# A change to a kernel

A Trainium2 kernel in raw Bass for eight cores. Each change is traced through the code before it is run; then its result is given, and at the end why.

## The inputs

From the reference program:

~~~python
kernel_name = 'mk_adj_resnorm_d1_adj_r2_9a4e15'
_drawn_inputs = setup_inputs
def setup_inputs(seed: int=0):
    np.random.seed(seed)
    _w = jnp.asarray
    def _rec_inputs():
        import jax
        import jax.numpy as jnp
        _gk = jax.random.key(seed)
        x = 7.22e-05 + 1 * jax.random.normal(jax.random.fold_in(_gk, 1), (128, 128, 512), jnp.float32)
        _a = jax.random.bernoulli(jax.random.fold_in(_gk, 2), 0.03125, (128, 128, 128))
        _a = jnp.logical_or(_a, jnp.eye(128, dtype=bool))
        adj = _a.astype(jnp.int32)
        return (x, adj)
    x, adj = _rec_inputs()
    def _L0_gnn_setup():
        import jax, jax.numpy as jnp
        import numpy as np
        import math
        D_MODEL = 512
        N_HEADS = 16
        D_HEAD = D_MODEL // N_HEADS
        B, S = (4, 1024)
        key = jax.random.key(seed)
        ks = jax.random.split(key, 10)
        x = jax.random.normal(ks[0], (B, S, D_MODEL), dtype=jnp.float32)
        mask = jax.random.randint(ks[1], (B, S, S), 0, 2, dtype=jnp.int32)
        eye = jnp.eye(S, dtype=jnp.int32)[None]
        mask = jnp.maximum(mask, eye)
        std = 1.0 / math.sqrt(D_MODEL)
        Wq = jax.random.normal(ks[2], (D_MODEL, D_MODEL), dtype=jnp.float32) * std
        Wk = jax.random.normal(ks[3], (D_MODEL, D_MODEL), dtype=jnp.float32) * std
        Wv = jax.random.normal(ks[4], (D_MODEL, D_MODEL), dtype=jnp.float32) * std
        Wo = jax.random.normal(ks[5], (D_MODEL, D_MODEL), dtype=jnp.float32) * std
        bq = jnp.zeros((D_MODEL,), dtype=jnp.float32)
        bk = jnp.zeros((D_MODEL,), dtype=jnp.float32)
        bv = jnp.zeros((D_MODEL,), dtype=jnp.float32)
        bo = jnp.zeros((D_MODEL,), dtype=jnp.float32)
        return {'x': x, 'mask': mask, 'Wq': Wq, 'bq': bq, 'Wk': Wk, 'bk': bk, 'Wv': Wv, 'bv': bv, 'Wo': Wo, 'bo': bo}
    _L0_gnn_all = _L0_gnn_setup()
    _L0_gnn_in = {k: v for k, v in _L0_gnn_all.items() if k in ('Wq', 'bq', 'Wk', 'bk', 'Wv', 'bv', 'Wo', 'bo')}
    del _L0_gnn_all
    return {'x': x, 'adj': adj, 'L0_gnn_Wq': _L0_gnn_in['Wq'], 'L0_gnn_bq': _L0_gnn_in['bq'], 'L0_gnn_Wk': _L0_gnn_in['Wk'], 'L0_gnn_bk': _L0_gnn_in['bk'], 'L0_gnn_Wv': _L0_gnn_in['Wv'], 'L0_gnn_bv': _L0_gnn_in['bv'], 'L0_gnn_Wo': _L0_gnn_in['Wo'], 'L0_gnn_bo': _L0_gnn_in['bo']}
def setup_inputs(seed=0):
    import zlib
    import numpy as np
    out = dict(_drawn_inputs(seed))
    spreads = {'L0_gnn_bq': (0.0, 0.1),
     'L0_gnn_bk': (0.0, 0.1),
     'L0_gnn_bv': (0.0, 0.1),
     'L0_gnn_bo': (0.0, 0.1)}
    factors = {}
    for name, (base, spread) in spreads.items():
        noise = np.random.default_rng([zlib.crc32(name.encode()), seed]).standard_normal(out[name].shape)
        drawn = base * np.exp(spread * noise) if base else spread * noise
        out[name] = jnp.asarray(drawn.astype(out[name].dtype))
    for name, factor in factors.items():
        out[name] = (out[name] * factor).astype(out[name].dtype)
    return out
~~~

## The kernel

This version passes the check below.

~~~python
from contextlib import ExitStack
import concourse.bass as bass
import numpy as np
from concourse import mybir
ALU = mybir.AluOpType
ACT = mybir.ActivationFunctionType
F32 = mybir.dt.float32
F32R = mybir.dt.float32r
I32 = mybir.dt.int32
AX_X = mybir.AxisListType.X
NCORES = 8
P = 128
GB = 4
DH = 32
MASKED = -3.0e38
EPS = 1e-5
def gnn_attention(nc, xT, x, adj, Wk, Wq, Wv, Wo, bkqv, bo, out):
    NB, S, D = x.shape
    KC = D // P
    H = D // DH
    HC = H // KC
    TOK = GB * S
    NG = NB // GB
    SCALE = float(DH) ** -0.5
    assert S == P and KC == GB == HC == 4 and NB % GB == 0 and NG >= 2 and NG % 2 == 0
    NU = NG * KC
    K, Q, V, O = range(4)
    A, B = range(2)
    ROW_SLOTS = 6
    V_SLOTS = 7
    OT_SLOTS = 6
    LAST = NU - 1
    FINAL = NB - GB
    WARM_UP = 10
    with ExitStack() as ctx:
        def sb(name, shape, dt=F32):
            return ctx.enter_context(nc.sbuf_tensor(name, shape, dt))
        def bank(name, shape):
            return ctx.enter_context(nc.psum_tensor(name, shape, F32))
        def sem(name):
            return ctx.enter_context(nc.semaphore(name))
        w_hi = [sb(f"w{w}_hi", [P, KC, D], F32R) for w in "kqvo"]
        w_lo = [sb(f"w{w}_lo", [P, KC, D], F32R) for w in "kqvo"]
        x_raw = sb("x_raw", [P, 2, TOK])
        w_raw = sb("w_raw", [P, D])
        xT_hi = [sb(f"xT_hi{i}", [P, KC, TOK], F32R) for i in range(2)]
        xT_lo = [sb(f"xT_lo{i}", [P, KC, TOK], F32R) for i in range(2)]
        k_all = sb("k_all", [P, 2, TOK])
        q_all = sb("q_all", [P, 2, TOK])
        v = sb("v", [P, V_SLOTS, D])
        probs = [sb(f"probs{i}", [P, H, S]) for i in range(2)]
        probsT = sb("probsT", [P, H, S])
        oT_hi = sb("oT_hi", [P, OT_SLOTS, TOK], F32R)
        oT_lo = sb("oT_lo", [P, OT_SLOTS, TOK], F32R)
        rows = sb("rows", [P, ROW_SLOTS, D])
        adj_in = sb("adj_in", [P, GB, S], I32)
        mask_add = sb("mask_add", [P, 2, GB, S])
        ident = sb("ident", [P, P])
        bias_cols = sb("bias_cols", [P, 3 * KC])
        bo_all = sb("bo_all", [P, D])
        neg_max = sb("neg_max", [P, 2, H])
        exp_sum = sb("exp_sum", [P, 2, H])
        inv_sum = sb("inv_sum", [P, 2, H])
        moments = sb("moments", [P, GB, 6])
        mean_var = sb("mean_var", [P, GB, 2])
        var_eps = sb("var_eps", [P, GB])
        rstd = sb("rstd", [P, GB])
        minus_half = sb("minus_half", [P, 1])
        eps = sb("eps", [P, 1])
        scores = bank("scores", [P, HC, GB * S])
        pT_bank = [bank(f"pT_bank{i}", [P, HC * S]) for i in range(2)]
        kq_bank = bank("kq_bank", [P, TOK])
        oy_bank = bank("oy_bank", [P, TOK])
        x_loaded = [[sem(f"x{i}_loaded{c}") for c in range(KC)] for i in range(2)]
        w_loaded = [[sem(f"w{w}_loaded{i}") for i in range(KC)] for w in "kqvo"]
        biases_loaded, bo_loaded = sem("biases_loaded"), sem("bo_loaded")
        adj_loaded = [sem(f"adj_loaded{i}") for i in range(GB)]
        rows_loaded = [sem(f"rows_loaded{i}") for i in range(ROW_SLOTS)]
        rows_stored = [sem(f"rows_stored{i}") for i in range(ROW_SLOTS)]
        cleared, ident_ready = sem("cleared"), sem("ident_ready")
        w_hi_ready = [sem(f"w{w}_hi_ready") for w in "kqvo"]
        w_lo_ready = [sem(f"w{w}_lo_ready") for w in "kqvo"]
        xT_hi_ready = sem("xT_hi_ready")
        xT_lo_first, xT_lo_ready = sem("xT_lo_first"), sem("xT_lo_ready")
        k_done, k_ready = sem("k_done"), sem("k_ready")
        q_done, q_ready = sem("q_done"), sem("q_ready")
        scores_done, masked, max_ready = sem("scores_done"), sem("masked"), sem("max_ready")
        exp_ready, inv_ready, probs_ready = sem("exp_ready"), sem("inv_ready"), sem("probs_ready")
        pT_done, pT_ready = sem("pT_done"), sem("pT_ready")
        mask_ready, v_done, v_ready = sem("mask_ready"), sem("v_done"), sem("v_ready")
        o_done, o_hi_ready, o_lo_ready = sem("o_done"), sem("o_hi_ready"), sem("o_lo_ready")
        y_done, bo_added, y_added = sem("y_done"), sem("bo_added"), sem("y_added")
        moments_ready, mean_ready = sem("moments_ready"), sem("mean_ready")
        var_ready, rstd_ready, normed = sem("var_ready"), sem("rstd_ready"), sem("normed")
        def w_staged(w, i):
            if w == V:
                return probs[1][:, HC * i:HC * (i + 1), :].rearrange("p h k -> p (h k)")
            if w < V and i < 2:
                return probs[0][:, HC * (2 * i + w):HC * (2 * i + w + 1), :].rearrange("p h k -> p (h k)")
            if w < V:
                return rows[:, GB, :] if (w, i) == (Q, 3) else v[:, GB + 2 * (i - 2) + w, :]
            return (rows[:, GB + 1, :], x_raw[:, 0, :], x_raw[:, 1, :], w_raw[:])[i]
        def bias(w, c):
            return bias_cols[:, KC * w + c:KC * w + c + 1]
        def x_staged(g, c):
            if g == 0:
                return probsT[:, HC * c:HC * (c + 1), :].rearrange("p h q -> p (h q)")
            return rows[:, c, :] if g == 1 else x_raw[:, c % 2, :]
        def v_batch(u, slot):
            r = u % KC
            if u < 2:
                b = 2 * u + slot
            elif r == 3:
                b = u + 2 + slot
            elif (r, slot) in ((0, A), (2, B)):
                b = u + 3 - r // 2
            else:
                return None
            return b if b < NB else None
        def o_batch(u, slot):
            r = u % KC
            if u >= KC and (r == 1 or (r, slot) in ((0, B), (2, A))):
                return u - 4 + (r == 2 or (r, slot) == (1, B))
            return None
        def o_batches(u):
            return [o_batch(u, slot) for slot in (A, B) if o_batch(u, slot) is not None]
        def o_bank(b, slot=None):
            if b < FINAL:
                return pT_bank[slot][:]
            return kq_bank[:] if b == FINAL else scores[:, b - FINAL - 1, :]
        def oT_cells(u):
            return oT_hi[:, u % OT_SLOTS, :], oT_lo[:, u % OT_SLOTS, :]
        def ot_bank(half):
            return scores[:, HC - 1, :] if half == 1 else oy_bank[:]
        def ot_cols(half):
            return slice(0, TOK) if half is None else slice(half * TOK // 2, (half + 1) * TOK // 2)
        def qk_bank(u, which):
            return oy_bank if (u, which) == (0, Q) else kq_bank
        def row_slot(b):
            return b % ROW_SLOTS
        def row_uses(b):
            return b // ROW_SLOTS + 1
        def row_cells(b):
            return rows[:, row_slot(b), :]
        def heads(i):
            return slice(HC * i, HC * (i + 1))
        def upto(eng, semaphore, count):
            if count > 0:
                eng.wait_ge(semaphore, count)
        def splits_x(u):
            g, r = u // KC + 1, u % KC
            if not 2 <= g < NG or r > 1:
                return []
            return [(g, 2 * r), (g, 2 * r + 1)]
        block = ctx.enter_context(nc.Block())
        @block.sync
        def _(sp):
            def load_x(g, c):
                if g == 2 and c < 2:
                    sp.wait_ge(w_lo_ready[O], c + 2)
                elif g >= 2:
                    sp.wait_ge(xT_lo_ready, KC * (g - 1) + c - 1)
                sp.dma_start(x_staged(g, c), xT[g, c]).then_inc(x_loaded[g % 2][c], 16)
            def load_weight(w, dram, i):
                sp.dma_start(w_staged(w, i), dram[i]).then_inc(w_loaded[w][i], 16)
            def load_adj(b):
                upto(sp, mask_ready, b - GB + 1)
                sp.dma_start(adj_in[:, b % GB, :], adj[b]).then_inc(adj_loaded[b % GB], 16)
            def load_rows(b):
                if b < GB:
                    sp.wait_ge(xT_lo_ready, b + 1)
                elif b < ROW_SLOTS:
                    sp.wait_ge(*((w_lo_ready[Q], KC) if b == GB else (w_lo_ready[O], 1)))
                upto(sp, rows_stored[row_slot(b)], 16 * (row_uses(b) - 1))
                sp.dma_start(row_cells(b), x[b]).then_inc(rows_loaded[row_slot(b)], 16)
            def store(b):
                sp.wait_ge(normed, b + 1)
                sp.dma_start(out[b], row_cells(b)).then_inc(rows_stored[row_slot(b)], 16)
            load_weight(K, Wk, 0)
            load_x(0, 0)
            load_weight(Q, Wq, 0)
            for c in range(1, KC):
                load_x(0, c)
            load_weight(K, Wk, 1)
            load_weight(Q, Wq, 1)
            sp.dma_start(bias_cols[:], bkqv).then_inc(biases_loaded, 16)
            for b in range(GB):
                load_adj(b)
            for i in range(KC):
                load_weight(V, Wv, i)
            load_weight(K, Wk, 2)
            load_weight(Q, Wq, 2)
            for c in range(KC):
                load_x(1, c)
            load_weight(K, Wk, 3)
            load_weight(Q, Wq, 3)
            for i in range(KC):
                load_weight(O, Wo, i)
            for b in range(GB, 2 * GB):
                load_adj(b)
            sp.dma_start(bo_all[:], bo.partition_broadcast(P)).then_inc(bo_loaded, 16)
            for b in range(GB):
                load_rows(b)
            load_x(2, 0)
            load_x(2, 1)
            for u in range(3, NU):
                if u >= KC and u + 4 < NB:
                    load_adj(u + 4)
                for b in o_batches(u - 1):
                    store(b)
                for g, c in splits_x(u):
                    if c < 2:
                        load_x(g, c + 2)
                    elif g + 1 < NG:
                        load_x(g + 1, c - 2)
                if u + 1 < NB:
                    load_rows(u + 1)
            for b in range(FINAL, NB):
                store(b)
            for slot in range(ROW_SLOTS):
                sp.wait_ge(rows_stored[slot], 16 * len(range(slot, NB, ROW_SLOTS)))
        @block.gpsimd
        def _(pool):
            def w_low(w, i):
                pool.wait_ge(w_hi_ready[w], i + 1)
                nc.gpsimd.tensor_tensor(w_lo[w][:, i, :], w_staged(w, i), w_hi[w][:, i, :].bitcast(F32),
                                        ALU.subtract).then_inc(w_lo_ready[w], 1)
            def xT_low(g, c):
                pool.wait_ge(xT_hi_ready, KC * g + c + 1)
                nc.gpsimd.tensor_tensor(xT_lo[g % 2][:, c, :], x_staged(g, c),
                                        xT_hi[g % 2][:, c, :].bitcast(F32),
                                        ALU.subtract).then_inc(xT_lo_ready, 1)
            def mask(b):
                g, i = divmod(b, GB)
                pool.wait_ge(adj_loaded[i], 16 * (g + 1))
                upto(pool, masked, KC * KC * (g - 1))
                nc.gpsimd.tensor_scalar(mask_add[:, g % 2, i, :], adj_in[:, i, :], 0.0, MASKED,
                                        ALU.is_equal, ALU.mult).then_inc(mask_ready, 1)
            def add_bo(b):
                if b == 0:
                    pool.wait_ge(bo_loaded, 16)
                pool.wait_ge(rows_loaded[row_slot(b)], 16 * row_uses(b))
                nc.gpsimd.tensor_tensor(row_cells(b), row_cells(b), bo_all[:],
                                        ALU.add).then_inc(bo_added, 1)
            def inverse_deviation(b):
                cell = slice(b % GB, b % GB + 1)
                pool.wait_ge(mean_ready, b + 1)
                nc.gpsimd.tensor_tensor(var_eps[:, cell], mean_var[:, b % GB, 1:2], eps[:],
                                        ALU.add).then_inc(var_ready, 1)
                pool.wait_ge(var_ready, b + 1)
                nc.gpsimd.tensor_tensor(rstd[:, cell], var_eps[:, cell], minus_half[:],
                                        ALU.pow).then_inc(rstd_ready, 1)
            nc.gpsimd.memset(ident[:], 0.0).then_inc(cleared, 1)
            pool.wait_ge(cleared, 1)
            nc.gpsimd.affine_select(out=ident[:], in_=ident[:], compare_op=ALU.not_equal, fill=1.0, base=0,
                                    pattern=[[-1, P]], channel_multiplier=1).then_inc(ident_ready, 1)
            nc.gpsimd.memset(minus_half[:], -0.5).then_inc(cleared, 1)
            nc.gpsimd.memset(eps[:], EPS).then_inc(cleared, 1)
            for b in range(GB):
                mask(b)
            pool.wait_ge(cleared, 3)
            for c in range(KC):
                xT_low(1, c)
            w_low(K, 3)
            mask(GB)
            mask(GB + 1)
            for u in range(2, NU):
                for b in o_batches(u - 1):
                    inverse_deviation(b)
                if u == 2:
                    mask(GB + 2)
                    mask(GB + 3)
                    for i in range(KC):
                        w_low(O, i)
                if u == 3:
                    for b in range(GB):
                        add_bo(b)
                if u >= KC and u + 4 < NB:
                    mask(u + 4)
                for g, c in splits_x(u):
                    xT_low(g, c)
                if 3 <= u < NU - 1:
                    add_bo(u + 1)
            for b in range(FINAL, NB):
                inverse_deviation(b)
        @block.scalar
        def _(act):
            def w_high(w, i):
                act.wait_ge(w_loaded[w][i], 16)
                nc.scalar.activation(w_hi[w][:, i, :], w_staged(w, i), ACT.Copy).then_inc(w_hi_ready[w], 1)
            def xT_high(g, c):
                act.wait_ge(x_loaded[g % 2][c], 16 * (g // 2 + 1))
                upto(act, q_done, KC * (g - 1))
                nc.scalar.activation(xT_hi[g % 2][:, c, :], x_staged(g, c), ACT.Copy).then_inc(xT_hi_ready, 1)
            def k_out(u):
                c = u % KC
                act.wait_ge(k_done, u + 1)
                upto(act, scores_done, u - 1)
                nc.scalar.activation(k_all[:, u % 2, :], kq_bank[:],
                                     ACT.Identity, bias=bias(K, c)).then_inc(k_ready, 1)
            def exps(u, i):
                two = u % 2
                act.wait_ge(max_ready, GB * u + i + 1)
                for h in range(HC * i, HC * (i + 1)):
                    last = nc.scalar.activation(probs[two][:, h, :], probs[two][:, h, :], ACT.Exp,
                                                bias=neg_max[:, two, h:h + 1],
                                                accum_out=exp_sum[:, two, h:h + 1])
                last.then_inc(exp_ready, 1)
            def probsT_out(u, i):
                act.wait_ge(pT_done, GB * u + i + 1)
                if u == 0:
                    act.wait_ge(xT_lo_first, KC)
                upto(act, o_done, u)
                nc.scalar.activation(probsT[:, heads(i), :].rearrange("p h q -> p (h q)"), pT_bank[i % 2][:],
                                     ACT.Copy).then_inc(pT_ready, 1)
            def oT_high(u, half=None):
                cols = ot_cols(half)
                act.wait_ge(o_done, u + 1 + (half or 0))
                upto(act, y_done, GB * ((u - OT_SLOTS) // KC + 1))
                nc.scalar.activation(oT_cells(u)[0][:, cols], ot_bank(half)[:, cols], ACT.Identity,
                                     bias=bias(V, u % KC)).then_inc(o_hi_ready, 1)
            w_high(K, 0)
            xT_high(0, 0)
            w_high(Q, 0)
            for c in range(1, KC):
                xT_high(0, c)
            w_high(K, 1)
            w_high(Q, 1)
            act.wait_ge(biases_loaded, 16)
            k_out(0)
            w_high(V, 0)
            w_high(V, 1)
            w_high(V, 2)
            k_out(1)
            w_high(V, 3)
            w_high(K, 2)
            w_high(Q, 2)
            exps(0, 0)
            exps(0, 1)
            xT_high(1, 0)
            exps(0, 2)
            xT_high(1, 1)
            exps(0, 3)
            xT_high(1, 2)
            xT_high(1, 3)
            k_out(2)
            for i in range(GB):
                probsT_out(0, i)
            w_high(K, 3)
            exps(1, 0)
            exps(1, 1)
            w_high(Q, 3)
            exps(1, 2)
            exps(1, 3)
            k_out(3)
            oT_high(0)
            for u in range(2, LAST):
                for g, c in splits_x(u):
                    xT_high(g, c)
                if u > 2:
                    k_out(u + 1)
                for i in range(GB):
                    probsT_out(u - 1, i)
                exps(u, 0)
                exps(u, 1)
                oT_high(u - 1)
                exps(u, 2)
                exps(u, 3)
                if u == 2:
                    for i in range(KC):
                        w_high(O, i)
            probsT_out(LAST - 1, 0)
            probsT_out(LAST - 1, 1)
            exps(LAST, 0)
            probsT_out(LAST - 1, 2)
            probsT_out(LAST - 1, 3)
            exps(LAST, 1)
            oT_high(LAST - 1)
            exps(LAST, 2)
            exps(LAST, 3)
            for i in range(GB):
                probsT_out(LAST, i)
            oT_high(LAST, 0)
            oT_high(LAST, 1)
        @block.vector
        def _(dve):
            def w_low(w, i):
                dve.wait_ge(w_hi_ready[w], i + 1)
                nc.vector.tensor_tensor(w_lo[w][:, i, :], w_staged(w, i), w_hi[w][:, i, :].bitcast(F32),
                                        ALU.subtract).then_inc(w_lo_ready[w], 1)
            def xT_low(g, c):
                dve.wait_ge(xT_hi_ready, KC * g + c + 1)
                nc.vector.tensor_tensor(xT_lo[g % 2][:, c, :], x_staged(g, c),
                                        xT_hi[g % 2][:, c, :].bitcast(F32),
                                        ALU.subtract).then_inc(xT_lo_first, 1)
            def q_out(u):
                c = u % KC
                dve.wait_ge(q_done, u + 1)
                upto(dve, scores_done, u - 1)
                nc.vector.tensor_scalar(q_all[:, u % 2, :], qk_bank(u, Q)[:], bias(Q, c), SCALE,
                                        ALU.add, ALU.mult).then_inc(q_ready, 1)
            def masked_scores(u, i):
                g = u // KC
                if u % KC == 0:
                    dve.wait_ge(mask_ready, GB * g + i + 1)
                dve.wait_ge(scores_done, u + 1)
                if (u, i) == (0, 0):
                    dve.wait_ge(w_lo_ready[K], 2)
                    dve.wait_ge(w_lo_ready[Q], 2)
                if (u, i) == (1, 0):
                    dve.wait_ge(w_lo_ready[V], KC)
                upto(dve, pT_done, GB * (u - 2) + i + 1)
                nc.vector.tensor_tensor(probs[u % 2][:, heads(i), :],
                                        scores[:, :, i * S:(i + 1) * S],
                                        mask_add[:, g % 2, i, :].unsqueeze(1).broadcast_to([P, HC, S]),
                                        ALU.add).then_inc(masked, 1)
            def maxima(u, i):
                two = u % 2
                dve.wait_ge(masked, GB * u + i + 1)
                nc.vector.tensor_reduce(neg_max[:, two, heads(i)], probs[two][:, heads(i), :], axis=AX_X,
                                        op=ALU.max, negate=True).then_inc(max_ready, 1)
            def masked_maxima(u, i):
                masked_scores(u, i)
                masked_scores(u, i + 1)
                maxima(u, i)
                maxima(u, i + 1)
            def normalise(u, i):
                two = u % 2
                dve.wait_ge(exp_ready, GB * u + i + 1)
                nc.vector.reciprocal(inv_sum[:, two, heads(i)], exp_sum[:, two, heads(i)]).then_inc(inv_ready, 1)
                dve.wait_ge(inv_ready, GB * u + i + 1)
                nc.vector.tensor_tensor(probs[two][:, heads(i), :], probs[two][:, heads(i), :],
                                        inv_sum[:, two, heads(i)].unsqueeze(2).broadcast_to([P, HC, S]),
                                        ALU.mult).then_inc(probs_ready, 1)
            def oT_low(u, half=None):
                cols = ot_cols(half)
                dve.wait_ge(o_hi_ready, u + 1 + (half or 0))
                hi, lo = oT_cells(u)
                nc.vector.scalar_tensor_tensor(lo[:, cols], ot_bank(half)[:, cols], bias(V, u % KC),
                                               hi[:, cols].bitcast(F32), ALU.add,
                                               ALU.subtract).then_inc(o_lo_ready, 1)
            def v_out(b, slot):
                dve.wait_ge(v_done, b + 1)
                upto(dve, o_done, KC * ((b - V_SLOTS) // GB + 1))
                if b in (GB, GB + 2):
                    dve.wait_ge(w_lo_ready[K], 3 + (b - GB) // 2)
                if b == GB + 1:
                    dve.wait_ge(w_lo_ready[Q], 3)
                nc.vector.tensor_copy(v[:, b % V_SLOTS, :], pT_bank[slot][:]).then_inc(v_ready, 1)
            def residual(b, slot=None):
                dve.wait_ge(y_done, b + 1)
                dve.wait_ge(bo_added, b + 1)
                nc.vector.tensor_tensor(row_cells(b), o_bank(b, slot), row_cells(b),
                                        ALU.add).then_inc(y_added, 1)
            def moments_of(b):
                dve.wait_ge(y_added, b + 1)
                nc.vector.bn_stats(moments[:, b % GB, :], row_cells(b)).then_inc(moments_ready, 1)
            def mean_and_variance(b):
                dve.wait_ge(moments_ready, b + 1)
                nc.vector.bn_aggr(mean_var[:, b % GB, :], moments[:, b % GB, :]).then_inc(mean_ready, 1)
            def result(b):
                cell = b % GB
                dve.wait_ge(rstd_ready, b + 1)
                nc.vector.tensor_scalar(row_cells(b), row_cells(b), mean_var[:, cell, 0:1],
                                        rstd[:, cell:cell + 1], ALU.subtract, ALU.mult).then_inc(normed, 1)
            def evict(u, slot):
                if v_batch(u, slot) is not None:
                    v_out(v_batch(u, slot), slot)
                if o_batch(u, slot) is not None:
                    residual(o_batch(u, slot), slot)
            w_low(K, 0)
            xT_low(0, 0)
            w_low(Q, 0)
            for c in range(1, KC):
                xT_low(0, c)
            w_low(K, 1)
            w_low(Q, 1)
            dve.wait_ge(biases_loaded, 16)
            q_out(0)
            for i in range(KC):
                w_low(V, i)
            masked_maxima(0, 0)
            masked_maxima(0, 2)
            w_low(K, 2)
            q_out(1)
            normalise(0, 0)
            evict(0, A)
            normalise(0, 1)
            w_low(Q, 2)
            normalise(0, 2)
            evict(0, B)
            normalise(0, 3)
            masked_maxima(1, 0)
            masked_maxima(1, 2)
            q_out(2)
            normalise(1, 0)
            evict(1, A)
            normalise(1, 1)
            w_low(Q, 3)
            normalise(1, 2)
            evict(1, B)
            normalise(1, 3)
            oT_low(0)
            for u in range(2, LAST):
                if u > 2:
                    evict(u - 1, B)
                for b in o_batches(u - 1):
                    moments_of(b)
                    mean_and_variance(b)
                for b in o_batches(u - 1):
                    result(b)
                masked_maxima(u, 0)
                masked_maxima(u, 2)
                q_out(u + 1)
                oT_low(u - 1)
                normalise(u, 0)
                normalise(u, 1)
                evict(u, A)
                if u < LAST - 1:
                    normalise(u, 2)
                    normalise(u, 3)
            masked_maxima(LAST, 0)
            normalise(LAST - 1, 2)
            normalise(LAST - 1, 3)
            masked_maxima(LAST, 2)
            oT_low(LAST - 1)
            moments_of(FINAL - 1)
            mean_and_variance(FINAL - 1)
            normalise(LAST, 0)
            normalise(LAST, 1)
            result(FINAL - 1)
            normalise(LAST, 2)
            normalise(LAST, 3)
            oT_low(LAST, 0)
            oT_low(LAST, 1)
            for b in range(FINAL, NB):
                residual(b)
                moments_of(b)
                mean_and_variance(b)
                if b > FINAL:
                    result(b - 1)
            result(NB - 1)
        @block.tensor
        def _(pe):
            def three_passes(dst, left, right, ready=None, chunks=range(KC)):
                for c in chunks:
                    if ready is not None:
                        ready(c)
                    for a, b in ((0, 0), (0, 1), (1, 0)):
                        last = nc.tensor.matmul(dst, left[a](c), right[b](c), start=(c == 0 and a == b),
                                                stop=(c == KC - 1 and a == 1))
                return last
            def x_ready(g, c):
                if g == 0:
                    pe.wait_ge(xT_lo_first, c + 1)
                else:
                    pe.wait_ge(xT_lo_ready, KC * (g - 1) + c + 1)
            def project(u, which, done, chunks=range(KC)):
                g, m = divmod(u, KC)
                def ready(c):
                    if u < KC:
                        pe.wait_ge(w_lo_ready[which], m + 1)
                    x_ready(g, c)
                last = three_passes(qk_bank(u, which)[:],
                                    [lambda c: w_hi[which][:, m, P * c:P * (c + 1)],
                                     lambda c: w_lo[which][:, m, P * c:P * (c + 1)]],
                                    [lambda c: xT_hi[g % 2][:, c, :], lambda c: xT_lo[g % 2][:, c, :]],
                                    ready if m == 0 or g == 0 else None, chunks)
                if KC - 1 in chunks:
                    last.then_inc(done, 1)
            def k_of(u):
                if u == 1:
                    pe.wait_ge(k_ready, 1)
                elif u > 1:
                    pe.wait_ge(q_ready, u)
                project(u, K, k_done)
            def q_of(u):
                if u > 0:
                    pe.wait_ge(k_ready, u + 1)
                project(u, Q, q_done)
            def v_of(b, u, slot):
                g, cols = b // GB, slice(b % GB * S, (b % GB + 1) * S)
                upto(pe, pT_ready, GB * (u - 1) + 3 + slot)
                def ready(c):
                    if b == 0:
                        pe.wait_ge(w_lo_ready[V], c + 1)
                    x_ready(g, c)
                three_passes(pT_bank[slot][:],
                             [lambda c: xT_hi[g % 2][:, c, cols], lambda c: xT_lo[g % 2][:, c, cols]],
                             [lambda c: w_hi[V][:, c, :], lambda c: w_lo[V][:, c, :]],
                             ready if b % GB == 0 else None).then_inc(v_done, 1)
            def scores_of(u):
                pe.wait_ge(k_ready, u + 1)
                pe.wait_ge(q_ready, u + 1)
                upto(pe, masked, GB * u)
                for i in range(GB):
                    cols = slice(i * S, (i + 1) * S)
                    for j in range(HC):
                        head = slice(DH * j, DH * (j + 1))
                        last = nc.tensor.matmul(scores[:, j, cols], q_all[head, u % 2, cols], k_all[head, u % 2, cols],
                                                start=True, stop=True, tile_position=(DH * j, 0))
                last.then_inc(scores_done, 1)
            def probs_transposed(u, i):
                pe.wait_ge(probs_ready, GB * u + i + 1)
                if i >= 2:
                    pe.wait_ge(pT_ready, GB * u + i - 1)
                elif v_batch(u, i) is not None:
                    pe.wait_ge(v_ready, v_batch(u, i) + 1)
                elif o_batch(u, i) is not None:
                    pe.wait_ge(y_added, o_batch(u, i) + 1)
                else:
                    upto(pe, pT_ready, GB * (u - 1) + 3 + i)
                for j in range(HC):
                    last = nc.tensor.transpose(pT_bank[i % 2][:, j * S:(j + 1) * S],
                                               probs[u % 2][:, HC * i + j, :], ident[:])
                last.then_inc(pT_done, 1)
            def attention_out(u, half=None):
                g, c = divmod(u, KC)
                pe.wait_ge(v_ready, GB * (g + 1))
                if u == 0:
                    pe.wait_ge(q_ready, 1)
                else:
                    pe.wait_ge(o_lo_ready, u)
                for i in range(GB) if half is None else (2 * half, 2 * half + 1):
                    pe.wait_ge(pT_ready, GB * u + i + 1)
                    for j in range(HC):
                        h = HC * c + j
                        last = nc.tensor.matmul(ot_bank(half)[DH * j:DH * (j + 1), i * S:(i + 1) * S],
                                                v[:, (GB * g + i) % V_SLOTS, DH * h:DH * (h + 1)],
                                                probsT[:, HC * i + j, :],
                                                start=True, stop=True, tile_position=(0, DH * j))
                last.then_inc(o_done, 1)
            def output_projection(b, slot=None, chunks=range(KC)):
                g, cols = b // GB, slice(b % GB * S, (b % GB + 1) * S)
                def ready(c):
                    if b == 0:
                        pe.wait_ge(w_lo_ready[O], c + 1)
                    pe.wait_ge(o_lo_ready, KC * g + c + 1 + (b >= NB - GB // 2 and c == KC - 1))
                last = three_passes(o_bank(b, slot),
                                    [lambda c: oT_cells(KC * g + c)[0][:, cols],
                                     lambda c: oT_cells(KC * g + c)[1][:, cols]],
                                    [lambda c: w_hi[O][:, c, :], lambda c: w_lo[O][:, c, :]],
                                    ready if b % GB == 0 or b >= FINAL else None, chunks)
                if KC - 1 in chunks:
                    last.then_inc(y_done, 1)
            def fill(u, slot):
                if v_batch(u, slot) is not None:
                    v_of(v_batch(u, slot), u, slot)
                if o_batch(u, slot) is not None:
                    upto(pe, pT_ready, GB * (u - 1) + 3 + slot)
                    output_projection(o_batch(u, slot), slot)
            pe.wait_ge(ident_ready, 1)
            for _ in range(WARM_UP):
                nc.tensor.matmul(scores[:, 0, :P], ident[:], ident[:], start=True, stop=True)
            for c in range(KC):
                project(0, K, k_done, (c,))
                project(0, Q, q_done, (c,))
            k_of(1)
            scores_of(0)
            q_of(1)
            fill(0, A)
            fill(0, B)
            for u in range(1, LAST):
                k_of(u + 1)
                if u == 2:
                    attention_out(0)
                probs_transposed(u - 1, 0)
                probs_transposed(u - 1, 1)
                scores_of(u)
                probs_transposed(u - 1, 2)
                probs_transposed(u - 1, 3)
                q_of(u + 1)
                if u > 1:
                    attention_out(u - 1)
                fill(u, A)
                fill(u, B)
            scores_of(LAST)
            probs_transposed(LAST - 1, 0)
            probs_transposed(LAST - 1, 1)
            pe.wait_ge(q_ready, NU)
            output_projection(FINAL, None, (0, 1))
            probs_transposed(LAST - 1, 2)
            probs_transposed(LAST - 1, 3)
            attention_out(LAST - 1)
            pe.wait_ge(masked, GB * NU)
            for b in range(FINAL + 1, NB):
                output_projection(b, None, (0, 1))
            for b in range(FINAL, NB):
                output_projection(b, None, (2,))
            for i in range(GB):
                probs_transposed(LAST, i)
            attention_out(LAST, 0)
            attention_out(LAST, 1)
            for b in range(FINAL, NB):
                output_projection(b, None, (3,))
def kernel(x, adj, L0_gnn_Wq, L0_gnn_bq, L0_gnn_Wk, L0_gnn_bk, L0_gnn_Wv, L0_gnn_bv, L0_gnn_Wo, L0_gnn_bo):
    import concourse.bacc as bacc
    from concourse.bass_utils import run_bass_kernel_spmd
    x, adj = np.asarray(x), np.asarray(adj)
    NB, S, D = x.shape
    per_core, KC = NB // NCORES, D // P
    def column_blocks(w):
        return np.asarray(w).reshape(KC, P, KC, P).transpose(2, 1, 0, 3).reshape(KC, P, D)
    def row_chunks(w):
        return np.asarray(w).reshape(KC, P, D)
    def columns(b):
        return np.asarray(b).reshape(KC, P).T
    shared = {
        "Wk": column_blocks(L0_gnn_Wk), "Wq": column_blocks(L0_gnn_Wq),
        "Wv": row_chunks(L0_gnn_Wv), "Wo": row_chunks(L0_gnn_Wo),
        "bkqv": np.concatenate([columns(b) for b in (L0_gnn_bk, L0_gnn_bq, L0_gnn_bv)], axis=1),
        "bo": np.asarray(L0_gnn_bo),
    }
    maps = []
    for core in range(NCORES):
        own = slice(core * per_core, (core + 1) * per_core)
        xT = x[own].reshape(per_core // GB, GB * S, KC, P).transpose(0, 2, 3, 1)
        arrays = {"xT": xT, "x": x[own], "adj": adj[own], **shared}
        maps.append({name: np.ascontiguousarray(a) for name, a in arrays.items()})
    nc = bacc.Bacc("TRN2", target_bir_lowering=False, num_devices=1)
    args = [nc.dram_tensor(name, a.shape, mybir.dt.from_np(a.dtype), kind="ExternalInput").ap()
            for name, a in maps[0].items()]
    args.append(nc.dram_tensor("result", (per_core, S, D), F32, kind="ExternalOutput").ap())
    gnn_attention(nc, *args)
    r = run_bass_kernel_spmd(nc, maps, core_ids=list(range(NCORES)))
    return np.concatenate([r.results[c]["result"] for c in range(NCORES)], axis=0)
~~~

## The check

Each version is built for the chip and then run in the instruction-level simulator with its race detector on. The run must end, and the outputs must be finite and agree with the reference within bounds. A version can fail by a data race, a semaphore race, a deadlock, NaN or inf, wrong values, a read of memory that it has not written, or a refusal by the build. The simulator fills memory that was never written with NaN and refuses most reads of bytes that still belong to an earlier tile.

## Change 1, to the kernel above

~~~diff
--- before.py
+++ after.py
@@ -56,6 +56,7 @@
         adj_in = sb("adj_in", [P, GB, S], I32)
         mask_add = sb("mask_add", [P, 2, GB, S])
         ident = sb("ident", [P, P])
+        ident_r = sb("ident_r", [P, P], F32R)
         bias_cols = sb("bias_cols", [P, 3 * KC])
         bo_all = sb("bo_all", [P, D])
         neg_max = sb("neg_max", [P, 2, H])
@@ -65,6 +66,7 @@
         mean_var = sb("mean_var", [P, GB, 2])
         var_eps = sb("var_eps", [P, GB])
         rstd = sb("rstd", [P, GB])
+        shift = sb("shift", [P, GB])
         minus_half = sb("minus_half", [P, 1])
         eps = sb("eps", [P, 1])
         scores = bank("scores", [P, HC, GB * S])
@@ -92,6 +94,8 @@
         y_done, bo_added, y_added = sem("y_done"), sem("bo_added"), sem("y_added")
         moments_ready, mean_ready = sem("moments_ready"), sem("mean_ready")
         var_ready, rstd_ready, normed = sem("var_ready"), sem("rstd_ready"), sem("normed")
+        rows_hi_ready, rows_lo_ready = sem("rows_hi_ready"), sem("rows_lo_ready")
+        shift_ready, final_normed = sem("shift_ready"), sem("final_normed")
         def w_staged(w, i):
             if w == V:
                 return probs[1][:, HC * i:HC * (i + 1), :].rearrange("p h k -> p (h k)")
@@ -130,6 +134,8 @@
             return kq_bank[:] if b == FINAL else scores[:, b - FINAL - 1, :]
         def oT_cells(u):
             return oT_hi[:, u % OT_SLOTS, :], oT_lo[:, u % OT_SLOTS, :]
+        def row_parts(b):
+            return xT_hi[NG % 2][:, b - FINAL, :], xT_lo[NG % 2][:, b - FINAL, :]
         def ot_bank(half):
             return scores[:, HC - 1, :] if half == 1 else oy_bank[:]
         def ot_cols(half):
@@ -159,7 +165,7 @@
                 if g == 2 and c < 2:
                     sp.wait_ge(w_lo_ready[O], c + 2)
                 elif g >= 2:
-                    sp.wait_ge(xT_lo_ready, KC * (g - 1) + c - 1)
+                    sp.wait_ge(xT_lo_ready, KC * (g - 2) + c - 1)
                 sp.dma_start(x_staged(g, c), xT[g, c]).then_inc(x_loaded[g % 2][c], 16)
             def load_weight(w, dram, i):
                 sp.dma_start(w_staged(w, i), dram[i]).then_inc(w_loaded[w][i], 16)
@@ -168,19 +174,21 @@
                 sp.dma_start(adj_in[:, b % GB, :], adj[b]).then_inc(adj_loaded[b % GB], 16)
             def load_rows(b):
                 if b < GB:
-                    sp.wait_ge(xT_lo_ready, b + 1)
+                    sp.wait_ge(xT_lo_first, KC + b + 1)
                 elif b < ROW_SLOTS:
                     sp.wait_ge(*((w_lo_ready[Q], KC) if b == GB else (w_lo_ready[O], 1)))
                 upto(sp, rows_stored[row_slot(b)], 16 * (row_uses(b) - 1))
                 sp.dma_start(row_cells(b), x[b]).then_inc(rows_loaded[row_slot(b)], 16)
             def store(b):
-                sp.wait_ge(normed, b + 1)
+                if FINAL <= b < NB - 1:
+                    sp.wait_ge(final_normed, b - FINAL + 1)
+                else:
+                    sp.wait_ge(normed, min(b, FINAL) + 1)
                 sp.dma_start(out[b], row_cells(b)).then_inc(rows_stored[row_slot(b)], 16)
             load_weight(K, Wk, 0)
-            load_x(0, 0)
+            for c in range(KC):
+                load_x(0, c)
             load_weight(Q, Wq, 0)
-            for c in range(1, KC):
-                load_x(0, c)
             load_weight(K, Wk, 1)
             load_weight(Q, Wq, 1)
             sp.dma_start(bias_cols[:], bkqv).then_inc(biases_loaded, 16)
@@ -190,10 +198,10 @@
                 load_weight(V, Wv, i)
             load_weight(K, Wk, 2)
             load_weight(Q, Wq, 2)
+            load_weight(K, Wk, 3)
+            load_weight(Q, Wq, 3)
             for c in range(KC):
                 load_x(1, c)
-            load_weight(K, Wk, 3)
-            load_weight(Q, Wq, 3)
             for i in range(KC):
                 load_weight(O, Wo, i)
             for b in range(GB, 2 * GB):
@@ -250,39 +258,48 @@
                 pool.wait_ge(var_ready, b + 1)
                 nc.gpsimd.tensor_tensor(rstd[:, cell], var_eps[:, cell], minus_half[:],
                                         ALU.pow).then_inc(rstd_ready, 1)
+            def minus_mean_scaled(b):
+                cell = slice(b % GB, b % GB + 1)
+                pool.wait_ge(rstd_ready, b + 1)
+                nc.gpsimd.tensor_scalar(shift[:, cell], mean_var[:, b % GB, 0:1], rstd[:, cell], -1.0,
+                                        ALU.mult, ALU.mult).then_inc(shift_ready, 1)
             nc.gpsimd.memset(ident[:], 0.0).then_inc(cleared, 1)
             pool.wait_ge(cleared, 1)
             nc.gpsimd.affine_select(out=ident[:], in_=ident[:], compare_op=ALU.not_equal, fill=1.0, base=0,
                                     pattern=[[-1, P]], channel_multiplier=1).then_inc(ident_ready, 1)
+            pool.wait_ge(ident_ready, 1)
+            nc.gpsimd.tensor_copy(ident_r[:], ident[:]).then_inc(ident_ready, 1)
             nc.gpsimd.memset(minus_half[:], -0.5).then_inc(cleared, 1)
             nc.gpsimd.memset(eps[:], EPS).then_inc(cleared, 1)
             for b in range(GB):
                 mask(b)
             pool.wait_ge(cleared, 3)
-            for c in range(KC):
-                xT_low(1, c)
             w_low(K, 3)
-            mask(GB)
-            mask(GB + 1)
-            for u in range(2, NU):
+            for u in range(1, NU):
                 for b in o_batches(u - 1):
                     inverse_deviation(b)
                 if u == 2:
-                    mask(GB + 2)
-                    mask(GB + 3)
                     for i in range(KC):
                         w_low(O, i)
-                if u == 3:
-                    for b in range(GB):
-                        add_bo(b)
+                if u < KC:
+                    mask(u + GB - 1)
+                if u == KC - 1:
+                    mask(u + GB)
                 if u >= KC and u + 4 < NB:
                     mask(u + 4)
                 for g, c in splits_x(u):
                     xT_low(g, c)
-                if 3 <= u < NU - 1:
-                    add_bo(u + 1)
+                for b in o_batches(u + 1):
+                    add_bo(b)
+                if u == LAST - 1:
+                    add_bo(FINAL)
+                    add_bo(FINAL + 1)
+            add_bo(FINAL + 2)
+            add_bo(FINAL + 3)
             for b in range(FINAL, NB):
                 inverse_deviation(b)
+                if b < NB - 1:
+                    minus_mean_scaled(b)
         @block.scalar
         def _(act):
             def w_high(w, i):
@@ -319,11 +336,20 @@
                 upto(act, y_done, GB * ((u - OT_SLOTS) // KC + 1))
                 nc.scalar.activation(oT_cells(u)[0][:, cols], ot_bank(half)[:, cols], ACT.Identity,
                                      bias=bias(V, u % KC)).then_inc(o_hi_ready, 1)
+            def rows_high(b):
+                act.wait_ge(bo_added, b + 1)
+                act.wait_ge(q_done, FINAL)
+                nc.scalar.activation(row_parts(b)[0], row_cells(b), ACT.Copy).then_inc(rows_hi_ready, 1)
+            def final_result(b):
+                cell = slice(b % GB, b % GB + 1)
+                act.wait_ge(rows_lo_ready, b - FINAL + 1)
+                act.wait_ge(shift_ready, b - FINAL + 1)
+                nc.scalar.activation(row_cells(b), o_bank(b), ACT.Identity, bias=shift[:, cell],
+                                     scale=rstd[:, cell]).then_inc(final_normed, 1)
             w_high(K, 0)
-            xT_high(0, 0)
+            for c in range(KC):
+                xT_high(0, c)
             w_high(Q, 0)
-            for c in range(1, KC):
-                xT_high(0, c)
             w_high(K, 1)
             w_high(Q, 1)
             act.wait_ge(biases_loaded, 16)
@@ -335,23 +361,16 @@
             w_high(V, 3)
             w_high(K, 2)
             w_high(Q, 2)
-            exps(0, 0)
-            exps(0, 1)
-            xT_high(1, 0)
-            exps(0, 2)
-            xT_high(1, 1)
-            exps(0, 3)
-            xT_high(1, 2)
-            xT_high(1, 3)
+            w_high(K, 3)
+            for i in range(GB):
+                exps(0, i)
+            w_high(Q, 3)
             k_out(2)
             for i in range(GB):
                 probsT_out(0, i)
-            w_high(K, 3)
-            exps(1, 0)
-            exps(1, 1)
-            w_high(Q, 3)
-            exps(1, 2)
-            exps(1, 3)
+            for i in range(GB):
+                exps(1, i)
+                xT_high(1, i)
             k_out(3)
             oT_high(0)
             for u in range(2, LAST):
@@ -378,10 +397,14 @@
             oT_high(LAST - 1)
             exps(LAST, 2)
             exps(LAST, 3)
+            for b in range(FINAL, NB):
+                rows_high(b)
             for i in range(GB):
                 probsT_out(LAST, i)
             oT_high(LAST, 0)
             oT_high(LAST, 1)
+            for b in range(FINAL, NB - 1):
+                final_result(b)
         @block.vector
         def _(dve):
             def w_low(w, i):
@@ -452,16 +475,25 @@
                 dve.wait_ge(bo_added, b + 1)
                 nc.vector.tensor_tensor(row_cells(b), o_bank(b, slot), row_cells(b),
                                         ALU.add).then_inc(y_added, 1)
+            def rows_low(b):
+                dve.wait_ge(rows_hi_ready, b - FINAL + 1)
+                hi, lo = row_parts(b)
+                nc.vector.tensor_tensor(lo, row_cells(b), hi.bitcast(F32),
+                                        ALU.subtract).then_inc(rows_lo_ready, 1)
             def moments_of(b):
-                dve.wait_ge(y_added, b + 1)
-                nc.vector.bn_stats(moments[:, b % GB, :], row_cells(b)).then_inc(moments_ready, 1)
+                if b < FINAL:
+                    dve.wait_ge(y_added, b + 1)
+                    nc.vector.bn_stats(moments[:, b % GB, :], row_cells(b)).then_inc(moments_ready, 1)
+                else:
+                    dve.wait_ge(y_done, b + 1)
+                    nc.vector.bn_stats(moments[:, b % GB, :], o_bank(b)).then_inc(moments_ready, 1)
             def mean_and_variance(b):
                 dve.wait_ge(moments_ready, b + 1)
                 nc.vector.bn_aggr(mean_var[:, b % GB, :], moments[:, b % GB, :]).then_inc(mean_ready, 1)
             def result(b):
                 cell = b % GB
                 dve.wait_ge(rstd_ready, b + 1)
-                nc.vector.tensor_scalar(row_cells(b), row_cells(b), mean_var[:, cell, 0:1],
+                nc.vector.tensor_scalar(row_cells(b), row_cells(b) if b < FINAL else o_bank(b), mean_var[:, cell, 0:1],
                                         rstd[:, cell:cell + 1], ALU.subtract, ALU.mult).then_inc(normed, 1)
             def evict(u, slot):
                 if v_batch(u, slot) is not None:
@@ -469,10 +501,9 @@
                 if o_batch(u, slot) is not None:
                     residual(o_batch(u, slot), slot)
             w_low(K, 0)
-            xT_low(0, 0)
+            for c in range(KC):
+                xT_low(0, c)
             w_low(Q, 0)
-            for c in range(1, KC):
-                xT_low(0, c)
             w_low(K, 1)
             w_low(Q, 1)
             dve.wait_ge(biases_loaded, 16)
@@ -500,6 +531,8 @@
             normalise(1, 2)
             evict(1, B)
             normalise(1, 3)
+            for c in range(KC):
+                xT_low(1, c)
             oT_low(0)
             for u in range(2, LAST):
                 if u > 2:
@@ -531,14 +564,13 @@
             result(FINAL - 1)
             normalise(LAST, 2)
             normalise(LAST, 3)
+            for b in range(FINAL, NB):
+                rows_low(b)
             oT_low(LAST, 0)
             oT_low(LAST, 1)
             for b in range(FINAL, NB):
-                residual(b)
                 moments_of(b)
                 mean_and_variance(b)
-                if b > FINAL:
-                    result(b - 1)
             result(NB - 1)
         @block.tensor
         def _(pe):
@@ -551,10 +583,10 @@
                                                 stop=(c == KC - 1 and a == 1))
                 return last
             def x_ready(g, c):
-                if g == 0:
-                    pe.wait_ge(xT_lo_first, c + 1)
+                if g < 2:
+                    pe.wait_ge(xT_lo_first, KC * g + c + 1)
                 else:
-                    pe.wait_ge(xT_lo_ready, KC * (g - 1) + c + 1)
+                    pe.wait_ge(xT_lo_ready, KC * (g - 2) + c + 1)
             def project(u, which, done, chunks=range(KC)):
                 g, m = divmod(u, KC)
                 def ready(c):
@@ -649,12 +681,20 @@
                 if o_batch(u, slot) is not None:
                     upto(pe, pT_ready, GB * (u - 1) + 3 + slot)
                     output_projection(o_batch(u, slot), slot)
+            def keep_clock(count):
+                for _ in range(count):
+                    nc.tensor.matmul(scores[:, 0, :P], ident[:], ident[:], start=True, stop=True)
+            def add_rows(b):
+                pe.wait_ge(ident_ready, 2)
+                pe.wait_ge(rows_lo_ready, b - FINAL + 1)
+                for part in row_parts(b):
+                    nc.tensor.matmul(o_bank(b), ident_r[:], part, start=False, stop=False)
             pe.wait_ge(ident_ready, 1)
-            for _ in range(WARM_UP):
-                nc.tensor.matmul(scores[:, 0, :P], ident[:], ident[:], start=True, stop=True)
+            keep_clock(WARM_UP)
             for c in range(KC):
                 project(0, K, k_done, (c,))
-                project(0, Q, q_done, (c,))
+                keep_clock((2, 1, 1, 0)[c])
+            q_of(0)
             k_of(1)
             scores_of(0)
             q_of(1)
@@ -672,9 +712,10 @@
                 q_of(u + 1)
                 if u > 1:
                     attention_out(u - 1)
+                if u == LAST - 1:
+                    scores_of(LAST)
                 fill(u, A)
                 fill(u, B)
-            scores_of(LAST)
             probs_transposed(LAST - 1, 0)
             probs_transposed(LAST - 1, 1)
             pe.wait_ge(q_ready, NU)
@@ -691,6 +732,8 @@
                 probs_transposed(LAST, i)
             attention_out(LAST, 0)
             attention_out(LAST, 1)
+            for b in range(FINAL, NB):
+                add_rows(b)
             for b in range(FINAL, NB):
                 output_projection(b, None, (3,))
 def kernel(x, adj, L0_gnn_Wq, L0_gnn_bq, L0_gnn_Wk, L0_gnn_bk, L0_gnn_Wv, L0_gnn_bv, L0_gnn_Wo, L0_gnn_bo):
~~~

### Trace

1. Hunks, in diff order.
- New SBUF `ident_r` (F32R, 512 B per partition) and `shift`; four new semaphores.
- `row_parts(b)` aliases `xT_hi[0]`/`xT_lo[0]`.
- SP: `xT_lo_ready` thresholds drop by 4; `load_rows(b<4)` waits on `xT_lo_first`; `store` splits between `normed` and `final_normed`; K3/Q3 load before x(1).
- Pool: `minus_mean_scaled`, the `ident_r` copy, no `xT_low(1,c)`, earlier `w_low(K,3)`, loop from u=1, masks redistributed, `add_bo` driven by `o_batches(u + 1)`.
- ACT: `rows_high`, `final_result`, reordered splits.
- DVE: `rows_low`, moments of the last group from PSUM, `xT_low(1,c)`.
- PE: `q_of(0)` split off, `keep_clock`, `scores_of(LAST)` moved, `add_rows`.

2. Constants: 128 batches over 8 cores give NB=16, so NG=4, NU=16, LAST=15, FINAL=12.

3. Group 1 of x. `x_staged(1,c)` is `rows` slot c. ACT runs `xT_high(1,i)` after `exps(1,i)`, bringing `xT_hi_ready` to 5..8. DVE runs `xT_low(1,c)` after `normalise(1, 3)`, bringing `xT_lo_first` to 5..8. PE first needs it in `v_of(4)` at `fill(2, B)`, through `KC * g + c + 1` = 5..8. `load_rows(0..3)` waits for 5..8, so the staged data has been read. Group 2 becomes Pool increments 1..4: `load_x(2,2)` waits for 1, `load_x(2,3)` for 2, which matches `x_raw` slots 0 and 1. This closes.

4. Masks. u=1: `mask(4)`; u=2: `mask(5)`; u=3: `mask(6)` and `mask(7)`; u=4: `mask(8)`. Each occurs once and in order. `mask(8)` waits `masked` 16, which unit 3 supplies; unit 4 needs `mask_ready` 5..8, all issued before that. No cycle here.

5. Can `w_lo_ready[K]` be met by the wrong increment? DVE makes K0, K1, K2 and Pool makes K3. ACT now runs `w_high(K, 3)` before `exps(0, i)`, so Pool's increment is no longer ordered after DVE's K2. ACT's `k_out(1)` precedes it and needs `project(1,K)`, which waited for 2, so K0 and K1 are safe. PE's wait for 3 in `k_of(2)` comes after `pe.wait_ge(q_ready, u)` with u=2, and DVE issues `q_out(1)` after `w_low(K, 2)`; the VectorE queue is strict FIFO, and the attached increment of `q_out(1)` comes from the later instruction. Three increments thus precede that wait. The wait for 4 needs all. The remaining concern is a detector that objects to unordered increments from two engines; the guarded data are right.

6. Start of PE. `qk_bank(0,Q)` is `oy_bank`, and `q_of(0)` waits on `w_lo_ready[Q]` 1. `keep_clock` writes scores bank 0 before `scores_of(0)`, on the same engine; MATMULs complete in program order. Nothing reads that bank in between.

7. `add_bo` coverage, by hand. `o_batch` gives u=4: B → 0; u=5: 1, 2; u=6: A → 3; u=7: none; u=8: 4; u=9: 5, 6; u=10: 7; u=12: 8; u=13: 9, 10; u=14: 11; u=15: r=3, none. The Pool loop is `for u in range(1, NU)` and asks for `o_batches(u + 1)`, so the last trip, u=15, asks for `o_batches(16)`. There r=0, slot B satisfies `u >= KC and ... (0, B)`, and `return u - 4 + (...)` yields 12. There is no upper bound, unlike `v_batch`, which has `b < NB`. So at u=15 Pool issues `add_bo(12)`.

8. Is batch 12 already done? At u=14, `if u == LAST - 1:` issues `add_bo(FINAL)` and `add_bo(FINAL + 1)`. Batches 0..11 give `bo_added` 12; then batch 12 gives 13 and batch 13 gives 14. The u=15 repeat gives 15, batch 14 gives 16, batch 15 gives 17. Batch 12 is therefore written twice: `row_cells(12) += bo_all` a second time.

9. Who reads those bytes? `rows_high(12)` does `act.wait_ge(bo_added, b + 1)`, that is 13, met by the first add. Its other wait is `q_done` 12, an old event. ACT then reads `rows` slot 0. Pool's second add waits only for `rows_loaded[0]`, already met, behind `inverse_deviation(11)`, which waits on `mean_ready` 12 from DVE. ACT reaches `rows_high(12)` after `exps(LAST, 3)`. Does either chain include the other? `mean_ready` 12 does not depend on `rows_high(12)`, and ACT waits on nothing Pool produced after the first add. Read and write are unordered: a race on slot 0. `rows_low(12)` on DVE waits only for `rows_hi_ready`, so it races with the same write.

10. Batch 14: `rows_high(14)` waits `bo_added` 15, now reached by the repeated batch-12 add. The real `add_bo(14)` is increment 16, so ACT's read of slot 2 can precede or overlap Pool's write. Batch 15 likewise waits for 16, met by batch 14's add. With batch 12's, these are three unordered pairs on ACT. On a schedule where Pool finishes early, batch 12 still gets 2·bo, with bo of spread 0.1, and normalisation does not remove it.

11. `row_parts`: last reads of `xT_hi[0]` are `q_of(11)` and `v_of(11)` at u=8. `q_done` 12 covers both, as PE completes in order. `add_rows` uses F32R for both operands, `start=False`, into banks opened by chunk 0. `o_bank` 12..15 are `kq_bank` and scores 0..2; the halves of unit 15 use `oy_bank` and scores 3, so no `start=True` clears an open group.

12. `scores_of(LAST)` moved ahead of `fill(14, A)`: it waits `k_ready` 16, `q_ready` 16, `masked` 60. DVE issues `q_out(15)` before `evict(14, A)`, and ACT's `k_out(15)` is early in its unit 14. No cycle.

13. Final PSUM reads: DVE `result(15)` reads scores bank 2; ACT `final_result` reads `kq_bank`, scores 0 and 1. ACT's `shift_ready` for b follows `mean_ready`, hence DVE's `bn_stats` of that bank. These do not collide.

14. Weighing: the cross-engine K increments are shielded by `q_ready`. The extra `add_bo(12)` is certain in the program on every schedule, and it leaves ACT and DVE reads of `rows` unordered against Pool writes. A data race is the forecast; wrong values in batch 12 would follow, and a semaphore complaint about `w_lo_ready[K]` is the lesser alternative.

Verdict before the run: it fails with a data race (chance of passing: 3 in 100).

### Result

The version failed with a data race.

~~~text
RaceCondition: Single-core race (core 0)
WRITE(rows) without proper synchronization with prior op READ(rows) which is Activation instruction #380, but this WRITE is only synchronized with Activation instructions through #371.
Prior Instruction I-1037 : ACT Activation wait:S[q_done]>=12 out=[dt.float32r@xT_hi0_set:[[2048, 128], [1, 512]]] in=[dt.float32@rows_set:[[3072, 128], [1, 512]], 0, 1, 0] func=ActivationFunctionType.Copy  update:S[rows_hi_ready]++1
Current Instruction I-348 :  PL TensorTensor wait:S[rows_loaded0]>=48 out=[dt.float32@rows_set:[[3072, 128], [1, 512]]] in=[dt.float32@rows_set:[[3072, 128], [1, 512]], dt.float32@bo_all_set:[[512, 128], [1, 512]]] op=AluOpType.add  update:S[bo_added]++1
~~~

## Trying a fix

Steps 7 to 10 found this. The Pool TensorTensor I-348, with `S[rows_loaded0]>=48`, is an `add_bo(12)`; Activation I-1037, with `S[q_done]>=12`, is `rows_high(12)` reading the same slot. The repeat from `o_batches(16)` must go, so `o_batches(u + 1)` needs a bound at `LAST`.

~~~diff
--- before.py
+++ after.py
@@ -290,6 +290,7 @@
                 for g, c in splits_x(u):
                     xT_low(g, c)
-                for b in o_batches(u + 1):
-                    add_bo(b)
+                if u < LAST:
+                    for b in o_batches(u + 1):
+                        add_bo(b)
                 if u == LAST - 1:
                     add_bo(FINAL)
~~~

Batches 0 to 11 now come once from the loop, 12 and 13 at unit 14, 14 and 15 after it: `bo_added` ends at 16 and each `rows_high(b)` waits for its own add. No wait or memory is added. The remaining risk is Pool's early `w_low(K, 3)`, whose increment is not ordered after VectorE's third one on `w_lo_ready[K]`; it would show as a semaphore race, though the first run got well past it. Chance of passing: 86 in 100.

The patched version passed the check.

The run confirms that the added `if u < LAST:` cures the fault: `add_bo(12)` is issued once and `bo_added` ends at 16. The patched version was not run on a chip. The patch gives up no part of the change and adds no order. Pool's early `w_low(K, 3)` stayed in place and the check raised nothing about it. One run with one schedule does not prove its order on `w_lo_ready[K]`; waiting for 3 before it would supply that.

## Why change 1 failed

Engines order only through semaphores, as the Trainium skill's big-picture page says, and a wait on `bo_added` orders a reader after its own batch's add only if no extra add has raised the count. Here the added `add_bo(12)` at u=15 raised it to 15, the count that `rows_high(14)` waits for. Before the change, `if 3 <= u < NU - 1:` bounded `add_bo(u + 1)`, and `o_batches` was asked only for `u - 1`.

A chip would be harmed: `bo` can enter batch 12 twice, and batches 14 and 15 can be split before their add.

The trace in hindsight. The forecast was right, and steps 7 to 10 decided it.

The counts in steps 3, 4, 8 and 12 recompute. Step 5 left a doubt about `w_lo_ready[K]`. The patched version keeps Pool's K3 increment beside VectorE's three, and the check passed it. The guarded data are right by the code: PE has the K2 split through `q_ready` before its wait for 3. K3's increment itself is ordered neither after that wait nor after the K2 increment, and the run reported nothing.

To carry over. When a loop switches from its own index bound to a helper asked for a later index, evaluate the helper at the last trip plus the offset. A repeated call rewrites its buffer and also shifts every later threshold on its semaphore.
